# A change to a kernel

A Trainium2 kernel in raw Bass. Each change is traced through the code before it is run; then its result is given, and at the end why.

## The inputs

From the reference program:

~~~python
kernel_name = 'mk_gps_d1_gnn_r32_1caf4e'
~~~

The reference program's inputs, by name, type and shape:

~~~text
x: float32 [3125, 256]
src: int32 [50000]
dst: int32 [50000]
edge_attr_128: float32 [50000, 128]
L0_gnn_W_edge: float32 [128, 256]
L0_gnn_b_edge: float32 [256]
L0_gnn_W1: float32 [256, 256]
L0_gnn_b1: float32 [256]
L0_gnn_W2: float32 [256, 256]
L0_gnn_b2: float32 [256]
L0_gnn_eps: float32 []
L0_gnn_gamma: float32 [256]
L0_gnn_beta: float32 [256]
L0_mix_Wq: float32 [256, 256]
L0_mix_Wkv: float32 [512, 256]
L0_mix_Wproj: float32 [256, 256]
L0_mix_bproj: float32 [256]
L0_ffn_Wr: float32 [256, 8]
L0_ffn_br: float32 [8]
L0_ffn_ln_g: float32 [8, 256]
L0_ffn_ln_b: float32 [8, 256]
L0_ffn_W1: float32 [8, 256, 1024]
L0_ffn_b1: float32 [8, 1024]
L0_ffn_W2: float32 [8, 1024, 256]
L0_ffn_b2: float32 [8, 256]
~~~

## The kernel

This version passes the check below. Parts that the changes do not touch are left out, as marked.

~~~python
import concourse.bass as bass
from concourse import mybir
from contextlib import ExitStack
F32 = mybir.dt.float32
F32R = mybir.dt.float32r
I32 = mybir.dt.int32
ALU = mybir.AluOpType
ACT = mybir.ActivationFunctionType
AX = mybir.AxisListType
PE = mybir.EngineType.PE
DVE = mybir.EngineType.DVE
ACT_ENGINE = mybir.EngineType.Activation
POOL = mybir.EngineType.Pool
P = 128
NODES, DIM = 3125, 256
EDGES, EDGE_DIM = 50000, 128
EXPERTS, HIDDEN = 8, 1024
HEAD_DIM = 32
HALVES = DIM // P
TILE = 125
TILES = NODES // TILE
CHUNK_TILES = 5
CHUNKS = TILES // CHUNK_TILES
GT = 6
GROUP = GT * P
GROUPS = -(-EDGES // GROUP)
# ... lines 27 to 43 left out
W_PIECE = 512
RAWS = 3
STORE_LAG = 6
# ... lines 47 to 57 stand in the diff
assert TAIL <= P and GROUPS % 2 == 0 and SLOTS <= LIST and YS == TOKS and MAIN % TOKS == 0 and MAIN % 2 == 0 and CHUNKS % 2 == 1 and 2 * (TILES + COL_CHUNKS) + 2 == GROUPS == SPLITS + 2
class Chain:
    def __init__(self, eng, sem, base=0):
        self.eng, self.sem, self.base, self.n = eng, sem, base, 0
    def __call__(self, ins):
        self.n += 1
        ins.then_inc(self.sem, 1)
        self.eng.wait_ge(self.sem, self.base + self.n)
def build(nc, a, out):
    with ExitStack() as ctx:
        def sb(name, shape, dt=F32):
            return ctx.enter_context(nc.sbuf_tensor(name, shape, dt))
        def sem(name):
            return ctx.enter_context(nc.semaphore(name))
        node_table = nc.dram_tensor("node_table", [NODES, DIM], F32).ap()
# ... lines 73 to 79 left out
        xs = sb("xs", [P, TILES, DIM])
        work_offset = next_offset()
        work = sb("work", [P, 9216])
        wts_offset = next_offset()
        wts = sb("wts", [P, 10752])
        def view(t, lo, *dims):
            n = 1
            for d in dims:
                n *= d
            v = t[:, lo:lo + n]
            if len(dims) == 2:
                v = v.rearrange("p (a b) -> p a b", b=dims[1])
            if len(dims) == 3:
                v = v.rearrange("p (a b c) -> p a b c", b=dims[1], c=dims[2])
            return v
        ea = view(work, 0, 2, GT, EDGE_DIM)
        xg_work = view(work, 1536, 2, GT, DIM)
# ... lines 97 to 103 stand in the diff
        ob = view(work, 6400, 2, 2 * CHUNK_TILES, P)
        oa = view(work, 0, 2, 2 * CHUNK_TILES, P)
        rt = view(work, 0, 6, TILES, EXPERTS)
        oh = work[:, 5120:5120 + 4 * CHUNK_TILES * LIST].rearrange("p (u s t c) -> p u s t c", u=2, s=2, t=CHUNK_TILES)
        tok = view(work, 0, TOKS, DIM)
        xeT = view(work, 1024, 2, HALVES, P)
        hid = view(work, 1536, 2, HIDDEN)
        ys = view(work, 3584, YS, DIM)
        raw = [wts[:, u * W_PIECE:(u + 1) * W_PIECE] for u in range(RAWS)]
# ... lines 113 to 130 left out
        rel = early[0:GROUPS, 1536:1536 + GROUP]
        src_i = early[0:GROUPS, 2304:2304 + GROUP].bitcast(I32)
        src_f = early[0:GROUPS, 3072:3072 + GROUP]
# ... lines 134 to 136 left out
        relT = sb("relT", [P, GROUPS, GT])
        srcT = sb("srcT", [P, GROUPS, GT], I32)
        idx_cur = sb("idx_cur", [P, GT], I32)
        base_row = sb("base_row", [1, P], I32)
        miss_i = sb("miss_i", [1, 1], I32)
        gstat = sb("gstat", [GROUPS, 4])
        w_edge = sb("w_edge", [P, DIM])
        eaT = sb("eaT", [P, 2, GT, P])
        w1 = sb("w1", [P, HALVES, DIM])
        w2_offset = next_offset()
        w2 = sb("w2", [P, HALVES, DIM])
# ... lines 148 to 151 left out
        wqT = sb("wqT", [P, HALVES, DIM])
        wkvT = sb("wkvT", [P, HALVES, 2 * DIM])
        wpT = sb("wpT", [P, HALVES, DIM])
# ... lines 155 to 160 left out
        b_edge = sb("b_edge", [P, DIM])
        cvec = sb("cvec", [P, 5, HALVES])
        B1, B2, GAMMA, BETA, BPROJ = range(5)
        eps1 = sb("eps1", [P, 1])
# ... lines 165 to 171 left out
        ident = sb("ident", [P, P])
# ... lines 173 to 175 left out
        st = sb("st", [P, TILES, 6])
        ln = sb("ln", [P, 8, TILES])
# ... lines 178 to 207 left out
        bank = [banks[:, i * 512:(i + 1) * 512] for i in range(8)]
        pair01 = banks[:, 0:2 * 512].rearrange("p (b c) -> p b c", b=2)
        eaT_out = pair01[:, :, 0:3 * P]
# ... lines 211 to 216 stand in the diff
        wc_sum = sem("wc_sum")
        wc_ready = sem("wc_ready")
        xw_done = sem("xw_done")
# ... lines 220 to 224 left out
        miss_known = sem("miss_known")
        small_in = sem("small_in")
        ids_in = sem("ids_in")
        pool_chain = sem("pool_chain")
# ... lines 229 to 240 stand in the diff
        tables_ready = sem("tables_ready")
        wT_ready = sem("wT_ready")
        wT_copied = sem("wT_copied")
# ... lines 244 to 298 left out
        x1_stored = [sem(f"x1_stored{c}") for c in range(CHUNKS)]
# ... lines 300 to 340 left out
        block = ctx.enter_context(nc.Block())
        def by_half(b):
            return b[:, 0:HALVES * P].rearrange("p (h c) -> p h c", h=HALVES)[:, :, 0:TILE]
# ... lines 344 to 349 stand in the diff
        def node_rows(dram, sbuf, c):
            d = dram[c * CHUNK_TILES * TILE:(c + 1) * CHUNK_TILES * TILE, :].rearrange("(p t) d -> p (t d)", p=TILE)
            sbuf = sbuf.rearrange("p t d -> p (t d)")
            return [(d[0:DMA_ROWS], sbuf[0:DMA_ROWS]), (d[DMA_ROWS:TILE], sbuf[DMA_ROWS:TILE])]
        def load_edges(sp, g, n, u, fresh):
            if not fresh:
                sp.wait_ge(eaT_ps, n - 1)
            rows = a["edge_attr_128"][bass.ds(g * GROUP, GROUP), :].rearrange("(p j) d -> p (j d)", j=GT)
            sp.dma_start(ea[:, u].rearrange("p j d -> p (j d)"), rows).then_inc(ea_in[u], 16)
        def load_tail(sp, n, u):
            sp.wait_ge(eaT_ps, n - 1)
            sp.dma_start(ea[0:TAIL, u, 0], a["edge_attr_128"][(GROUPS - 1) * GROUP:EDGES, :]).then_inc(ea_in[u], 16)
        def transpose_edges(pe, n, r, u, fresh=False, tiles=GT):
# ... lines 363 to 378 left out
        def embed_tail(pe, n, u):
            pe.wait_ge(eaT_ready, n + 1)
            pe.wait_ge(sums_done, PAIRS * n)
            nc.tensor.matmul(bank[2][:, 0:DIM], eaT[:, u, 0], w_edge[:], start=True, stop=True).then_inc(e_ready, PAIRS)
# ... lines 383 to 440 left out
        def add_nodes(dve, n, r, b, u):
            for q in range(PAIRS):
                dve.wait_ge(e_ready, PAIRS * n + q + 1)
                dve.wait_ge(xg_in[b][q], 32 * (r + 1))
                nc.vector.tensor_tensor(msg[:, u, 2 * q:2 * q + 2],
                                        bank[2 + q][:].rearrange("p (k c) -> p k c", k=2),
                                        xg[b][:, 2 * q:2 * q + 2], ALU.add).then_inc(sums_done, 1)
        def add_window(dve, n, start, mixed, fresh=False):
# ... lines 449 to 453 left out
            nc.vector.tensor_tensor(w, bank[5][:, DIM:2 * DIM].rearrange("p (h c) -> p h c", h=HALVES),
                                    w, ALU.add).then_inc(agg_read, 1)
# ... lines 456 to 473 left out
        def store_split(sp, i):
            e, lo = i // W_PIECES, i % W_PIECES * W_PIECE
            sp.wait_ge(raw_low, i + 1)
            sp.dma_start(split_table[e, :, lo:lo + W_PIECE], raw_hi[i % RAWS][:].bitcast(F32)).then_inc(split_stored[i % RAWS], 16)
            sp.dma_start(split_table[e, :, W_COLS + lo:W_COLS + lo + W_PIECE], raw_lo[i % RAWS][:].bitcast(F32)).then_inc(split_stored[i % RAWS], 16)
        def round_high(act, i):
# ... lines 480 to 482 left out
            nc.scalar.copy(raw_hi[i % RAWS][:], raw[i % RAWS]).then_inc(raw_high, 1)
# ... lines 484 to 491 left out
        def load_biases(sp, e):
            sp.dma_start(bias[:, e % 2, 0:HIDDEN], a["L0_ffn_b1"][e].partition_broadcast(P)).then_inc(bias_in[e % 2], 16)
            sp.dma_start(bias[:, e % 2, HIDDEN:HIDDEN + DIM], a["L0_ffn_b2"][e].partition_broadcast(P)).then_inc(bias_in[e % 2], 16)
        @block.sync
        def _(sp):
            def load_x(c):
                for d, s in node_rows(a["x"], xs[:, c * CHUNK_TILES:(c + 1) * CHUNK_TILES], c):
                    sp.dma_start(s, d).then_inc(x_in[c], 16)
            load_x(0)
            sp.wait_ge(ids_memset, 2)
            for name, t in (("dst", dst_i), ("src", src_i)):
                v = a[name]
# ... lines 504 to 525 stand in the diff
            for t, name in ((ln_g, "L0_ffn_ln_g"), (ln_b, "L0_ffn_ln_b")):
# ... lines 527 to 536 stand in the diff
                load_edges(sp, n, n, n % 2, False)
                with nc.allow_non_contiguous_dma(reason="small columns of constants"):
# ... lines 539 to 545 left out
                if 0 <= c < CHUNKS:
                    for d, s in node_rows(a["x"], xs[:, c * CHUNK_TILES:(c + 1) * CHUNK_TILES], c):
# ... lines 548 to 553 left out
            sp.wait_ge(miss_known, 1)
# ... lines 555 to 580 left out
            sp.wait_ge(y_sum, CHUNKS - 1)
# ... lines 582 to 586 left out
            def weights_there(e):
                sp.wait_ge(bias_in[e % 2], 32 * (e // 2 + 1))
                sp.wait_ge(w_in[e % 2], 16 * (e // 2 + 1))
                sp.sem_inc(w_ready, 1)
            sp.wait_ge(tk_stored, 32 * CHUNKS)
# ... lines 592 to 609 left out
        def _(pool):
            step = Chain(pool, pool_chain)
            nc.gpsimd.iota(iota_i[:], pattern=[[1, P]], base=0, channel_multiplier=0).then_inc(consts_made, 1)
            nc.gpsimd.iota(part_i[:], pattern=[[1, 1]], base=0, channel_multiplier=1).then_inc(consts_made, 1)
            nc.gpsimd.iota(tokid_i[:].rearrange("p (c k) -> p c k", c=CHUNKS), pattern=[[CHUNK_TILES * TILE, CHUNKS], [1, CHUNK_TILES]], base=0,
                           channel_multiplier=CHUNK_TILES).then_inc(consts_made, 1)
            step(nc.gpsimd.memset(ident[:], 0.0))
            nc.gpsimd.affine_select(out=ident[:], in_=ident[:], compare_op=ALU.not_equal, fill=1.0, base=0,
                                    pattern=[[-1, P]], channel_multiplier=1).then_inc(consts_made, 1)
            nc.gpsimd.memset(ones[:], 1.0).then_inc(consts_made, 1)
            nc.gpsimd.memset(wc_rows[:], 0.0).then_inc(consts_made, 1)
            pool.wait_ge(consts_made, 6)
            nc.gpsimd.tensor_copy(turn_route[:, 0:P], ident[:]).then_inc(consts_made, 1)
            nc.gpsimd.tensor_copy(turn_route[:, P + HALVES * EXPERTS:], ident[:]).then_inc(consts_made, 1)
            step(nc.gpsimd.memset(below[:], 1.0))
            nc.gpsimd.affine_select(out=below[:], in_=below[:], compare_op=ALU.is_gt, fill=0.0, base=0,
                                    pattern=[[1, P]], channel_multiplier=-1).then_inc(consts_made, 1)
            step(nc.gpsimd.memset(blocks[:], 0.0))
            for b in range(P // HEAD_DIM):
                s = slice(b * HEAD_DIM, (b + 1) * HEAD_DIM)
                step(nc.gpsimd.memset(blocks[s, s], 1.0))
# ... lines 631 to 640 stand in the diff
                    pool.wait_ge(sums_done, PAIRS * (n - NB + 1))
                for j in range(tiles):
                    pool.indirect_dma_start(out=xg[n % NB][0:rows, j], out_offset=None, in_=node_table,
                                            in_offset=bass.IndirectOffsetOnAxis(ap=srcT[0:rows, n, j:j + 1], axis=0)
                                            ).then_inc(xg_in[n % NB][j // 2], 16)
            pool.wait_ge(miss_known, 1)
            again = pool.value_load(miss_i[0:1, 0:1], min_val=0, max_val=1)
            with pool.If(again > 0):
                with pool.Fori(0, WINDOWS) as w:
                    with pool.Fori(0, GROUPS) as g:
# ... lines 651 to 657 left out
                        pool.sem_inc(pool_passed, 1)
# ... lines 659 to 664 left out
            for c in range(1, CHUNKS):
                pool.wait_ge(y_relu, 2 * c + 2)
                nc.gpsimd.tensor_tensor(y_cur[c], y_cur[c], qT[:, :, c * CHUNK_TILES * TILE:(c + 1) * CHUNK_TILES * TILE],
                                        ALU.add).then_inc(y_sum, 1)
            pool.wait_ge(tk_stored, 32 * CHUNKS)
# ... lines 670 to 672 left out
            def fetch(j, r, u, fresh):
                pool.wait_ge(tok_in[u], 16 * r)
                nc.gpsimd.tensor_copy(tokc[:, u:u + 1], tok_i[:, bass.ds(j, 1)]).then_inc(cur_ready, 1)
# ... lines 676 to 678 left out
                pool.sem_inc(pool_passed, 1)
# ... lines 680 to 682 left out
            def put(j, u, b, fresh=False):
                if not fresh:
                    pool.wait_ge(acc_in, 16 * j)
                nc.gpsimd.tensor_copy(rowc[:, u:u + 1], row_i[:, bass.ds(j, 1)]).then_inc(row_ready, 1)
                pool.wait_ge(row_ready, j + 1)
                pool.wait_ge(y_w, j + 1)
                pool.sem_inc(pool_passed, 1)
                pool.indirect_dma_start(out=out, out_offset=bass.IndirectOffsetOnAxis(ap=rowc[:, u:u + 1], axis=0),
                                        in_=ys[:, b], in_offset=None, bounds_check=NODES - 1, oob_is_err=False,
                                        compute_op=ALU.add).then_inc(acc_in, 16)
# ... lines 693 to 713 left out
        def _(pe):
            pe.wait_ge(consts_made, 12)
            def keep_busy(b, n):
# ... lines 717 to 728 stand in the diff
                if c == 0:
                    pe.wait_ge(wc_ready, 2)
                pe.wait_ge(xT_copied, 3 * c + 3)
                lo = c * CHUNK_TILES * TILE
                for j, (a0, n) in enumerate(((0, SPLIT), (SPLIT, CHUNK_TILES - SPLIT))):
                    first = XROWS - EXPERTS - (j * CHUNKS + c) * EXPERTS
                    for h in range(HALVES):
                        last = nc.tensor.matmul(bank[7][0:XROWS, 0:n * TILE], wc_rows[:, h, first:first + XROWS],
# ... lines 737 to 776 stand in the diff
                if t == 0:
                    pe.wait_ge(miss_known, 1)
                else:
                    pe.wait_ge(mx_qT, t)
                for k in range(HALVES):
                    last = nc.tensor.matmul(bank[6][0:TILE, :], qT[:, k, t * TILE:(t + 1) * TILE], wkvT[:, k], start=(k == 0), stop=(k == 1))
# ... lines 783 to 831 left out
                                                start=(h == 0), stop=(h == 1))
                    last.then_inc(ao_ps, 1)
# ... lines 834 to 840 stand in the diff
                if n + 1 < GROUPS:
                    transpose_group(n + 1)
                if n < GROUPS - 1:
                    embed_edges(pe, n, n % 2, n == 0)
                else:
                    embed_tail(pe, n, n % 2)
# ... lines 847 to 852 stand in the diff
                    aggregate(pe, n - 1, (n - 1) % 2, n == 1)
                if n < 2 * TILES:
# ... lines 855 to 869 left out
            with pe.If(again > 0):
# ... lines 871 to 873 left out
                nc.tensor.transpose(bank[4][:, GT * GROUPS:(GT + 1) * GROUPS], rel[:, 0:P], ident[0:GROUPS, 0:GROUPS]).then_inc(pass_T, 1)
# ... lines 875 to 994 left out
            def slot_down(j, e, fresh):
# ... lines 996 to 1001 left out
                for k in range(HIDDEN // P):
                    if k % 4 == 0:
                        pe.wait_ge(hidT_low, 2 * j + k // 4 + 1)
                    lo = HALVES * HIDDEN + k * DIM
# ... lines 1006 to 1040 left out
            with pe.If(second > 0):
                slots(MAIN, SLOTS - MAIN)
            with pe.Else():
# ... lines 1044 to 1062 stand in the diff
                act.wait_ge(xT_ps, c + 1)
# ... lines 1064 to 1085 stand in the diff
                if t >= 1:
                    act.wait_ge(mx_k, t)
                    act.wait_ge(mx_ctx, t)
                nc.scalar.activation(ek[0:TILE], bank[6][0:TILE, 0:DIM], ACT.Exp).then_inc(mx_kv_out, 1)
                nc.scalar.activation(bank[6][0:TILE, 0:DIM], bank[6][0:TILE, 0:DIM], ACT.Relu).then_inc(mx_kv_out, 1)
                nc.scalar.copy(v_t[0:TILE, :, 0:P], bank[6][0:TILE, DIM:2 * DIM].rearrange("p (h c) -> p h c", h=HALVES)
# ... lines 1092 to 1102 left out
            def copy_attn_w():
                act.wait_ge(attn_w_ps, 2)
                nc.scalar.copy(attn_w[:], bank[7][:].rearrange("p (h c) -> p h c", h=2)).then_inc(attn_w_copied, 1)
# ... lines 1106 to 1116 left out
                                         bias=cvec[:, BPROJ, o:o + 1]).then_inc(ao_ready, 1)
            def copy_group(n):
                if n < GROUPS - 1:
# ... lines 1120 to 1131 stand in the diff
                    else:
                        mix_q(n // 2 - 1)
                if n == DEN0:
# ... lines 1135 to 1150 left out
                if n == 4:
                    act.wait_ge(weights_in, WEIGHT_DMAS * 16)
                    nc.scalar.copy(w1_hi[:], w1[:]).then_inc(w12_high, 1)
                if n == 6:
                    nc.scalar.copy(w2_hi[:], w2[:]).then_inc(w12_high, 1)
# ... lines 1156 to 1166 left out
            def high_h(c, u):
# ... lines 1168 to 1171 left out
                nc.scalar.copy(h_hi[:, u], hT[:, :, c * COLS:(c + 1) * COLS]).then_inc(h_high, 1)
# ... lines 1173 to 1228 left out
            act.wait_ge(tk_ready, CHUNKS)
# ... lines 1230 to 1242 left out
            def slot_high(j, u, fresh):
# ... lines 1244 to 1246 left out
                nc.scalar.copy(xeT_hi[:, u], xeT[:, u]).then_inc(xe_hi, 1)
            def slot_weigh(j, b):
                act.wait_ge(y_b, j + 1)
                nc.scalar.activation(ys[:, b], ys[:, b], ACT.Identity, scale=slot_f[:, 1, bass.ds(j, 1)]).then_inc(y_w, 1)
# ... lines 1251 to 1275 left out
                slots(MAIN, SLOTS - MAIN)
            with act.Else():
                act.nop()
# ... lines 1279 to 1349 stand in the diff
            step(nc.vector.scalar_tensor_tensor(out=span, in0=dst_f, scalar=float(FAR), in1=rel,
                                                op0=ALU.is_lt, op1=ALU.mult))
            nc.vector.tensor_reduce(gstat[:, 1:2], span, AX.X, ALU.max).then_inc(top_ready, 1)
            dve.wait_ge(top_T, 1)
            step(nc.vector.tensor_reduce(gstat[0:1, 3:4], bank[6][0:1, 0:GROUPS], AX.X, ALU.max))
            nc.vector.tensor_scalar(miss_i[:], gstat[0:1, 3:4], float(WINDOW), None, ALU.is_ge).then_inc(miss_known, 1)
            dve.wait_ge(miss_known, 1)
            def mix_h(t):
# ... lines 1358 to 1360 left out
                nc.vector.scalar_tensor_tensor(out=w, in0=qT[:, :, t * TILE:(t + 1) * TILE], scalar=eps1[:], in1=w,
                                               op0=ALU.mult, op1=ALU.add).then_inc(mx_h, 1)
            def h_group(n):
                if n % 2 == 0 and n < 2 * TILES:
                    if n // 2 % CHUNK_TILES == 0:
                        dve.wait_ge(xT_copied, 3 * (n // 2 // CHUNK_TILES + 1))
                    mix_h(n // 2)
            def mix_k(t):
# ... lines 1369 to 1371 left out
                nc.vector.scalar_tensor_tensor(out=k_t[0:TILE], in0=ek[0:TILE], scalar=1.0, in1=bank[6][0:TILE, 0:DIM],
                                               op0=ALU.min, op1=ALU.add).then_inc(mx_k, 1)
            def mix_q(t):
                dve.wait_ge(mx_q_out, 2 * t + 2)
                nc.vector.scalar_tensor_tensor(out=qT[:, :, t * TILE:(t + 1) * TILE], in0=eq[:], scalar=1.0, in1=by_half(bank[6]),
                                               op0=ALU.min, op1=ALU.add).then_inc(mx_qT, 1)
            def mask_context():
                dve.wait_ge(mx_ctx, TILES)
                for h in range(HALVES):
                    c = bank[7][:, h * (P + 2):h * (P + 2) + P + 1]
                    nc.vector.tensor_tensor(ctx_m[:, h], c[:, 0:P], blocks[:], ALU.mult).then_inc(ctx_masked, 1)
# ... lines 1383 to 1389 left out
            def attn_norm(c):
# ... lines 1391 to 1393 left out
                nc.vector.scalar_tensor_tensor(out=qn, in0=dinv[:, c % 2], scalar=1e6,
                                               in1=qT[:, :, c * COLS:(c + 1) * COLS],
                                               op0=ALU.min, op1=ALU.mult).then_inc(qn_ready, 1)
            def windows_from(g):
                return nc.values_load_multi_w_load_instructions(base_row[0:1, g:g + GT], engines=(DVE,), min_val=0,
# ... lines 1399 to 1401 left out
            for n in range(GROUPS):
                if n + 1 < GROUPS:
                    h_group(n + 1)
                last = n == GROUPS - 1
                if n >= 2:
                    add_window(dve, n - 2, starts[(n - 2) % GT], mixed_by(n + 1), n == 2)
                if n >= 2:
                    dve.wait_ge(agg_ready, n - 1)
                if last:
                    mark_tail(dve, n % 2)
                elif n < 2 or n > 2 * TILES:
                    mark_window(dve, n, n % 2)
                else:
                    if n == 2:
# ... lines 1416 to 1435 left out
                if n == 5:
                    dve.wait_ge(w12_high, 1)
                    nc.vector.tensor_tensor(w1_lo[:], w1[:], w1_hi[:].bitcast(F32), ALU.subtract).then_inc(w12_low, 1)
                if n == 7:
                    dve.wait_ge(w12_high, 2)
                    nc.vector.tensor_tensor(w2_lo[:], w2[:], w2_hi[:].bitcast(F32), ALU.subtract).then_inc(w12_low, 1)
# ... lines 1442 to 1449 left out
            with dve.If(again > 0):
                nc.vector.tensor_scalar(rel, rel, float(WINDOW), None, ALU.is_ge).then_inc(pass_tables, 1)
                dve.wait_ge(pass_tables, 1)
                nc.vector.scalar_tensor_tensor(out=rel, in0=dst_f, scalar=float(4 * FAR), in1=rel,
                                               op0=ALU.add, op1=ALU.mult).then_inc(pass_tables, 1)
                dve.wait_ge(pass_tables, 2)
                nc.vector.tensor_scalar(rel, rel, float(4 * FAR), None, ALU.subtract).then_inc(pass_tables, 1)
# ... lines 1457 to 1461 left out
                nc.vector.memset(relT[:, GROUPS - 1], -4.0 * FAR).then_inc(pass_tables, 1)
# ... lines 1463 to 1465 left out
                with dve.Fori(0, WINDOWS) as w:
                    dve.wait_ge(pass_done, w + 1)
                    dve.sem_inc(pass_begun, 1)
# ... lines 1469 to 1514 left out
            nc.vector.tensor_scalar(bns[:, 0], mv[:, :, 1], LN_EPS, None, ALU.add).then_inc(bn_step, 1)
# ... lines 1516 to 1519 left out
            nc.vector.tensor_tensor(bns[:, 3], cvec[:, BETA], bns[:, 0], ALU.subtract).then_inc(bn_step, 1)
            dve.wait_ge(x_again, 32 * CHUNKS)
# ... lines 1522 to 1536 left out
            nc.vector.tensor_tensor(y_cur[0], y_cur[0], qT[:, :, 0:CHUNK_TILES * TILE], ALU.add).then_inc(y_first, 1)
            for c in range(CHUNKS):
                for b, m in enumerate((2, 2, 1)):
# ... lines 1540 to 1543 left out
                    rows = xs[0:TILE, t:t + m].rearrange("p m (h w) -> p m h w", h=HALVES)
                    nc.vector.tensor_tensor(rows, turned, rows, ALU.add).then_inc(x1_ready, 1)
                    nc.vector.tensor_tensor(logits[0:TILE, t:t + m], pair[:, :, P:P + EXPERTS], logits[0:TILE, t:t + m], ALU.add
                                            ).then_inc(lg_added, 1)
                dve.wait_ge(x1_ready, 3 * c + 3)
                for k in range(CHUNK_TILES):
                    t = c * CHUNK_TILES + k
                    last = nc.vector.bn_stats(st[0:TILE, t], xs[0:TILE, t])
# ... lines 1552 to 1558 stand in the diff
            nc.vector.tensor_scalar(L[3], L[3], LN_EPS, None, ALU.add).then_inc(l2_step, 1)
            by_t = lambda v: v.unsqueeze(2).to_broadcast([TILE, TILES, EXPERTS])
            by_e = lambda v: v.unsqueeze(1).to_broadcast([TILE, TILES, EXPERTS])
            lg = logits[0:TILE]
            dve.wait_ge(lg_added, 3 * CHUNKS)
            dve.wait_ge(l2_sd, 1)
            step(nc.vector.tensor_tensor(L[0], L[6], L[7], ALU.mult))
            step(nc.vector.reciprocal(L[4], L[0]))
            nc.vector.scalar_tensor_tensor(out=L[5], in0=L[1], scalar=-0.5, in1=L[4],
                                           op0=ALU.mult, op1=ALU.mult).then_inc(l2_step, 1)
            step(nc.vector.reciprocal(L[3], L[6]))
            step(nc.vector.tensor_tensor(lg, lg, by_t(L[3]), ALU.mult))
            step(nc.vector.tensor_tensor(lg, lg, by_e(br[0:TILE]), ALU.add))
            R, S = rt[0:TILE], rs[0:TILE]
            for s, src in ((0, lg), (1, R[:, 3])):
# ... lines 1574 to 1577 left out
                if s == 1:
                    nc.vector.tensor_tensor(S[:, 2], S[:, 1], S[:, 0], ALU.subtract).then_inc(gate_in, 1)
# ... lines 1580 to 1583 left out
            nc.vector.tensor_tensor(R[:, 2], R[:, 0], R[:, 1], ALU.add).then_inc(cnt_ready, 1)
# ... lines 1585 to 1605 left out
            nc.vector.tensor_tensor(S[:, 5], S[:, 3], S[:, 4], ALU.mult).then_inc(gate_ready, 1)
# ... lines 1607 to 1731 left out
~~~

## The check

Each version is built for the chip and then run in the instruction-level simulator with its race detector on. The run must end, and the outputs must be finite and agree with the reference within bounds. A version can fail by a data race, a semaphore race, a deadlock, NaN or inf, wrong values, a read of memory that it has not written, or a refusal by the build. The simulator fills memory that was never written with NaN and refuses most reads of bytes that still belong to an earlier tile.

## Change 1, to the kernel above

~~~diff
--- before.py
+++ after.py
@@ -47,11 +47,11 @@
 W_PIECES = W_COLS // W_PIECE
 SPLITS = EXPERTS * W_PIECES
 CONST_DMAS = 10
-WEIGHT_DMAS = 7
+WEIGHT_DMAS = 5
 SPLIT = 3
 XROWS = 2 * CHUNKS * EXPERTS
-STAGES = 4
-LEAD = ((0,), (1, 2), (3, 4))
+ROUNDS = ((0, 1), (1, 2), (2, 3), (3, 5))
+BY_POOL = 3
 FAR = 8192
 LN_EPS = 1e-5
 DMA_ROWS = 112
@@ -97,7 +97,7 @@
         xg = [xg_work[:, 0], xg_work[:, 1]]
         msg = view(work, 4608, 2, GT, DIM)
         onehot = view(work, 7680, 2, GT, P)
-        table_stage = view(work, 1536, STAGES * CHUNK_TILES, DIM).rearrange("p (u t) d -> p u t d", u=STAGES)
+        table_stage = [view(t, o, CHUNK_TILES, DIM) for t, o in ((work, 1536), (work, 2816), (work, 4096), (work, 5376), (wts, 0))]
         w_natural = view(work, 7168, 8, DIM)
         z1 = view(work, 0, 2, HALVES, COLS)
         y_cur = [view(work, o, HALVES, CHUNK_TILES * TILE) for o in (0, 1250, 5120, 6370, 7620)]
@@ -211,6 +211,7 @@
         numbers = bank[7][:, 3 * P:4 * P]
         x_in = [sem(f"x_in{c}") for c in range(CHUNKS)]
         consts_in = sem("consts_in")
+        w_edge_in = sem("w_edge_in")
         weights_in = sem("weights_in")
         xT_ps = sem("xT_ps")
         xT_copied = sem("xT_copied")
@@ -229,12 +230,15 @@
         pool_passed = sem("pool_passed")
         consts_made = sem("consts_made")
         dve_chain = sem("dve_chain")
+        stats_ready = sem("stats_ready")
         var_ready = sem("var_ready")
         sd_ready = sem("sd_ready")
         ln_ready = sem("ln_ready")
         xn_ready = sem("xn_ready")
-        rows_ready = sem("rows_ready")
-        rows_stored = [sem(f"rows_stored{i}") for i in range(STAGES)]
+        xn_last = sem("xn_last")
+        rows_pool = sem("rows_pool")
+        rows_dve = sem("rows_dve")
+        rows_stored = sem("rows_stored")
         ids_memset = sem("ids_memset")
         rel_ready = sem("rel_ready")
         ids_T = sem("ids_T")
@@ -344,6 +348,16 @@
         def experts_of(engine, j, n):
             return nc.values_load_multi_w_load_instructions(ej_i[0:1, bass.ds(j + 3, n)], engines=(engine,), min_val=0,
                                                             max_val=EXPERTS - 1)[1]
+        def moments_to_ln(eng, chain, t, n):
+            s = st[0:TILE, bass.ds(t, n)].rearrange("p t s -> p s t")
+            L = ln[0:TILE, :, bass.ds(t, n)]
+            chain(eng.tensor_tensor(L[:, 0], s[:, 1], s[:, 4], ALU.subtract))
+            chain(eng.tensor_tensor(L[:, 1], s[:, 1], s[:, 4], ALU.add))
+            chain(eng.tensor_tensor(L[:, 0], L[:, 0], L[:, 0], ALU.mult))
+            chain(eng.tensor_tensor(L[:, 2], s[:, 2], s[:, 5], ALU.add))
+            chain(eng.scalar_tensor_tensor(out=L[:, 2], in0=L[:, 2], scalar=4.0 / DIM, in1=L[:, 0],
+                                                 op0=ALU.mult, op1=ALU.add))
+            chain(eng.tensor_scalar(L[:, 2], L[:, 2], 0.25, LN_EPS, ALU.mult, ALU.add))
         def by_fives(nodes, c):
             v = nodes[:, :, c * CHUNK_TILES * TILE:(c + 1) * CHUNK_TILES * TILE]
             return v.rearrange("q h (p k) -> q h k p", k=CHUNK_TILES)
@@ -504,22 +518,9 @@
                 full = (GROUPS - 1) * GROUP
                 sp.dma_start(t[0:GROUPS - 1], v[0:full].rearrange("(g e) -> g e", e=GROUP)).then_inc(ids_in, 16)
                 sp.dma_start(t[GROUPS - 1:GROUPS, 0:TAIL], v[full:EDGES].unsqueeze(0)).then_inc(ids_in, 16)
-            load_x(2)
+            load_x(3)
             load_x(4)
-            weights = [
-                (w_natural[:, 0:2], a["L0_mix_Wq"].rearrange("(r p) c -> p r c", p=P)),
-                (w_natural[:, 2:6], a["L0_mix_Wkv"].rearrange("(r p) c -> p r c", p=P)),
-                (w_natural[:, 6:8], a["L0_mix_Wproj"].rearrange("(r p) c -> p r c", p=P)),
-                (w_edge[:], a["L0_gnn_W_edge"]),
-                (w1[:], a["L0_gnn_W1"].rearrange("(k p) c -> p k c", p=P)),
-                (w2[:], a["L0_gnn_W2"].rearrange("(k p) c -> p k c", p=P)),
-                (eps1[:], a["L0_gnn_eps"].partition_broadcast(P)),
-            ]
-            assert len(weights) == WEIGHT_DMAS
-            for s, d in weights:
-                sp.dma_start(s, d).then_inc(weights_in, 16)
             load_edges(sp, 0, 0, 0, True)
-            load_edges(sp, 1, 1, 1, True)
             loads = [(br[:], a["L0_ffn_br"].partition_broadcast(P))]
             for n, name in enumerate(("L0_gnn_b1", "L0_gnn_b2", "L0_gnn_gamma", "L0_gnn_beta", "L0_mix_bproj")):
                 loads.append((cvec[:, n], a[name].rearrange("(h p) -> p h", p=P)))
@@ -527,10 +528,18 @@
                 for h in range(HALVES):
                     loads.append((t[:, :, h], a[name][:, h * P:(h + 1) * P].rearrange("e p -> p e")))
             assert len(loads) == CONST_DMAS
-            for c in range(CHUNKS):
-                sp.wait_ge(rows_ready, c + 1)
-                for d, s in node_rows(node_table, table_stage[:, c % STAGES], c):
-                    sp.dma_start(d, s).then_inc(rows_stored[c % STAGES], 16)
+            for c, ready, n in ((0, rows_pool, 1), (1, rows_pool, 2), (4, rows_dve, 1), (2, rows_pool, 3), (3, rows_dve, 2)):
+                sp.wait_ge(ready, n)
+                for d, s in node_rows(node_table, table_stage[c], c):
+                    sp.dma_start(d, s).then_inc(rows_stored, 16)
+            sp.dma_start(w_edge[:], a["L0_gnn_W_edge"]).then_inc(w_edge_in, 16)
+            sp.dma_start(w_natural[:, 2:6], a["L0_mix_Wkv"].rearrange("(r p) c -> p r c", p=P)).then_inc(weights_in, 16)
+            load_edges(sp, 1, 1, 1, True)
+            sp.dma_start(w_natural[:, 0:2], a["L0_mix_Wq"].rearrange("(r p) c -> p r c", p=P)).then_inc(weights_in, 16)
+            sp.dma_start(w_natural[:, 6:8], a["L0_mix_Wproj"].rearrange("(r p) c -> p r c", p=P)).then_inc(weights_in, 16)
+            sp.dma_start(w1[:], a["L0_gnn_W1"].rearrange("(k p) c -> p k c", p=P)).then_inc(weights_in, 16)
+            sp.dma_start(w2[:], a["L0_gnn_W2"].rearrange("(k p) c -> p k c", p=P)).then_inc(weights_in, 16)
+            sp.wait_ge(rows_stored, 32 * CHUNKS)
             for i in range(RAWS):
                 load_raw(sp, i)
             for n in range(2, GROUPS - 1):
@@ -631,10 +640,27 @@
             nc.gpsimd.memset(tiny[:], 1e-30).then_inc(consts_made, 1)
             nc.gpsimd.memset(qT[:, :, NODES:NODES_PAD], 0.0).then_inc(consts_made, 1)
             nc.gpsimd.memset(v_t[:], 1.0).then_inc(consts_made, 1)
+            def moments(r):
+                lo, hi = ROUNDS[r]
+                pool.wait_ge(stats_ready, r + 1)
+                moments_to_ln(nc.gpsimd, step, lo * CHUNK_TILES, (hi - lo) * CHUNK_TILES)
+                pool.sem_inc(var_ready, 1)
+            def add_bias(c):
+                if c == 0:
+                    pool.wait_ge(small_in, 48)
+                pool.wait_ge(xn_ready, CHUNK_TILES * (c + 1))
+                nc.gpsimd.tensor_tensor(table_stage[c][0:TILE], xs[0:TILE, c * CHUNK_TILES:(c + 1) * CHUNK_TILES],
+                                        b_edge[0:TILE].unsqueeze(1).to_broadcast([TILE, CHUNK_TILES, DIM]), ALU.add
+                                        ).then_inc(rows_pool, 1)
+            for r in range(3):
+                moments(r)
+            add_bias(0)
+            moments(3)
+            for c in range(1, BY_POOL):
+                add_bias(c)
             nc.gpsimd.memset(hT[:], 0.0).then_inc(h_zero, 1)
-            for u in range(STAGES):
-                pool.wait_ge(rows_stored[u], 32 * len(range(u, CHUNKS, STAGES)))
-            pool.wait_ge(tables_ready, 5)
+            pool.wait_ge(rows_stored, 32 * CHUNKS)
+            pool.wait_ge(tables_ready, 2)
             for n in range(GROUPS):
                 rows, tiles = (P, GT) if n < GROUPS - 1 else (TAIL, 1)
                 if n >= NB:
@@ -717,12 +743,19 @@
                 for i in range(n):
                     nc.tensor.matmul(bank[b][:, 0:P], ones[:], ones[:], start=True, stop=True)
             def x_transpose(c):
-                pe.wait_ge(xn_ready, CHUNK_TILES * (c + 1))
-                pe.wait_ge(xT_copied, 3 * c)
+                if c < CHUNKS - 1:
+                    pe.wait_ge(xn_ready, CHUNK_TILES * (c + 1))
+                else:
+                    pe.wait_ge(xn_last, CHUNK_TILES)
+                if c == 1:
+                    pe.wait_ge(wc_ready, 1)
+                    pe.wait_ge(tables_ready, 2)
+                if c >= 2:
+                    pe.wait_ge(xT_copied, 3 * (c - 1))
                 for k in range(CHUNK_TILES):
                     for h in range(HALVES):
                         o = ((k % 2) * HALVES + h) * TILE
-                        last = nc.tensor.transpose(bank[k // 2][:, o:o + TILE],
+                        last = nc.tensor.transpose(bank[3 * (c % 2) + k // 2][:, o:o + TILE],
                                                    xs[0:TILE, c * CHUNK_TILES + k, h * P:(h + 1) * P], ident[0:TILE, 0:TILE])
                 last.then_inc(xT_ps, 1)
             def x_route(c):
@@ -737,40 +770,46 @@
                                                 qT[:, h, lo + a0 * TILE:lo + (a0 + n) * TILE], start=(c == 0 and j == 0 and h == 0),
                                                 stop=(c == CHUNKS - 1), skip_group_check=True)
                 last.then_inc(xw_done, 1)
-            pe.wait_ge(small_in, 32)
+            pe.wait_ge(small_in, 48)
             for k in range(HALVES):
                 last = nc.tensor.matmul(bank[3][:, 0:EXPERTS], ones[:], wr[:, k], start=(k == 0), stop=(k == 1))
             last.then_inc(wc_sum, 1)
             keep_busy(0, 16)
             pe.wait_ge(rel_ready, 1)
-            nc.tensor.transpose(bank[6][0:1, 0:GROUPS], gstat[:, 0:1], ident[0:GROUPS, 0:GROUPS])
-            for j in range(GT):
-                nc.tensor.transpose(bank[4][:, j * GROUPS:(j + 1) * GROUPS], rel[:, j:GROUP:GT], ident[0:GROUPS, 0:GROUPS])
-            nc.tensor.transpose(bank[4][:, GT * GROUPS:(GT + 1) * GROUPS], rel[:, 0:P], ident[0:GROUPS, 0:GROUPS])
             for j in range(GT):
                 nc.tensor.transpose(bank[5][:, j * GROUPS:(j + 1) * GROUPS], src_f[:, j:GROUP:GT], ident[0:GROUPS, 0:GROUPS])
             nc.tensor.transpose(bank[5][:, GT * GROUPS:(GT + 1) * GROUPS], src_f[:, 0:P], ident[0:GROUPS, 0:GROUPS]).then_inc(ids_T, 1)
             x_transpose(0)
+            x_transpose(1)
             x_route(0)
-            x_transpose(1)
             x_transpose(2)
             x_route(1)
-            pe.wait_ge(weights_in, WEIGHT_DMAS * 16)
-            pe.wait_ge(tables_ready, 5)
-            for rb in range(8):
-                for k in range(HALVES):
-                    if rb < 2:
-                        o = bank[3][:, k * 256 + rb * P:k * 256 + (rb + 1) * P]
-                    elif rb < 6:
-                        o = bank[4 + k][:, (rb - 2) * P:(rb - 1) * P]
-                    else:
-                        o = bank[6][:, k * 256 + (rb - 6) * P:k * 256 + (rb - 5) * P]
-                    last = nc.tensor.transpose(o, w_natural[:, rb, k * P:(k + 1) * P], ident[:])
-            last.then_inc(wT_ready, 1)
             x_transpose(3)
             x_route(2)
             x_transpose(4)
             x_route(3)
+            pe.wait_ge(xT_copied, 3 * (CHUNKS - 1))
+            pe.wait_ge(rel_ready, 2)
+            nc.tensor.transpose(bank[5][0:1, 0:GROUPS], gstat[:, 0:1], ident[0:GROUPS, 0:GROUPS])
+            for j in range(GT):
+                nc.tensor.transpose(bank[6][:, j * GROUPS:(j + 1) * GROUPS], rel[:, j:GROUP:GT], ident[0:GROUPS, 0:GROUPS])
+            nc.tensor.transpose(bank[6][:, GT * GROUPS:(GT + 1) * GROUPS], rel[:, 0:P], ident[0:GROUPS, 0:GROUPS]).then_inc(ids_T, 1)
+            def turn_weights():
+                pe.wait_ge(weights_in, WEIGHT_DMAS * 16)
+                pe.wait_ge(miss_known, 1)
+                for rb in range(2, 6):
+                    for k in range(HALVES):
+                        last = nc.tensor.transpose(bank[5 + k][:, (rb - 2) * P:(rb - 1) * P], w_natural[:, rb, k * P:(k + 1) * P],
+                                                   ident[:])
+                last.then_inc(wT_ready, 1)
+                pe.wait_ge(wT_copied, 2)
+                for rb in range(2):
+                    for i in range(2):
+                        for k in range(HALVES):
+                            last = nc.tensor.transpose(bank[5 + i][:, k * 256 + rb * P:k * 256 + (rb + 1) * P],
+                                                       w_natural[:, 6 * i + rb, k * P:(k + 1) * P], ident[:])
+                last.then_inc(wT_ready, 1)
+                pe.wait_ge(wT_copied, 4)
             def transpose_group(n):
                 transpose_edges(pe, n, n // 2, n % 2, n == 0, GT if n < GROUPS - 1 else 1).then_inc(eaT_ps, 1)
             def mix_kv(t):
@@ -834,7 +873,7 @@
             pe.wait_ge(xT_copied, 3 * CHUNKS)
             transpose_group(0)
             x_route(4)
-            pe.wait_ge(wT_copied, 4)
+            pe.wait_ge(w_edge_in, 16)
             for n in range(GROUPS):
                 if n >= 2:
                     turn_window(pe, n - 2)
@@ -847,6 +886,7 @@
                 if n == 0:
                     pe.wait_ge(top_ready, 1)
                     nc.tensor.transpose(bank[6][0:1, 0:GROUPS], gstat[:, 1:2], ident[0:GROUPS, 0:GROUPS]).then_inc(top_T, 1)
+                    turn_weights()
                 if n == DEN0:
                     attn_weights()
                 if n >= 1:
@@ -1044,19 +1084,21 @@
                 pe.nop()
         @block.scalar
         def _(act):
+            for c in (1, 2):
+                for d, s in node_rows(a["x"], xs[:, c * CHUNK_TILES:(c + 1) * CHUNK_TILES], c):
+                    act.dma_start(s, d).then_inc(x_in[c], 16)
             act.dma_start(b_edge[:], a["L0_gnn_b_edge"].partition_broadcast(P)).then_inc(small_in, 16)
             with nc.allow_non_contiguous_dma(reason="small columns of constants"):
                 act.dma_start(wr[:], a["L0_ffn_Wr"].rearrange("(k p) e -> p k e", p=P)).then_inc(small_in, 16)
-            for c in (1, 3):
-                for d, s in node_rows(a["x"], xs[:, c * CHUNK_TILES:(c + 1) * CHUNK_TILES], c):
-                    act.dma_start(s, d).then_inc(x_in[c], 16)
-            act.wait_ge(consts_made, 12)
-            def normalise_x(r, chunks):
-                lo, hi = chunks[0] * CHUNK_TILES, (chunks[-1] + 1) * CHUNK_TILES
+            act.dma_start(eps1[:], a["L0_gnn_eps"].partition_broadcast(P)).then_inc(small_in, 16)
+            nc.scalar.preload_act_table(ACT.Sqrt)
+            def normalise_x(r):
+                lo, hi = ROUNDS[r]
+                tiles = slice(lo * CHUNK_TILES, hi * CHUNK_TILES)
                 act.wait_ge(var_ready, r + 1)
-                nc.scalar.activation(ln[0:TILE, 3, lo:hi], ln[0:TILE, 2, lo:hi], ACT.Sqrt).then_inc(sd_ready, 1)
+                nc.scalar.activation(ln[0:TILE, 3, tiles], ln[0:TILE, 2, tiles], ACT.Sqrt).then_inc(sd_ready, 1)
                 act.wait_ge(ln_ready, r + 1)
-                for t in range(lo, hi):
+                for t in range(lo * CHUNK_TILES, (lo + 1) * CHUNK_TILES):
                     nc.scalar.activation(xs[0:TILE, t], xs[0:TILE, t], ACT.Identity, bias=ln[0:TILE, 5, t:t + 1],
                                          scale=ln[0:TILE, 4, t:t + 1]).then_inc(xn_ready, 1)
             def copy_xT(c):
@@ -1064,22 +1106,15 @@
                 for b, m in enumerate((2, 2, 1)):
                     t = c * CHUNK_TILES + 2 * b
                     nc.scalar.copy(qT[:, :, t * TILE:(t + m) * TILE].rearrange("p h (m c) -> p h m c", m=m),
-                                   bank[b][:, 0:m * HALVES * TILE].rearrange("p (m h c) -> p h m c", m=m, h=HALVES)
+                                   bank[3 * (c % 2) + b][:, 0:m * HALVES * TILE].rearrange("p (m h c) -> p h m c", m=m, h=HALVES)
                                    ).then_inc(xT_copied, 1)
-            normalise_x(0, LEAD[0])
+            for r in range(3):
+                normalise_x(r)
             copy_xT(0)
-            normalise_x(1, LEAD[1])
-            copy_xT(1)
-            normalise_x(2, LEAD[2])
-            copy_xT(2)
-            act.wait_ge(wT_ready, 1)
-            nc.scalar.copy(wqT[:], bank[3][:].rearrange("p (k c) -> p k c", k=2)).then_inc(wT_copied, 1)
-            for k in range(2):
-                nc.scalar.copy(wkvT[:, k], bank[4 + k][:]).then_inc(wT_copied, 1)
-            nc.scalar.copy(wpT[:], bank[6][:].rearrange("p (k c) -> p k c", k=2)).then_inc(wT_copied, 1)
-            for c in range(3, CHUNKS):
+            normalise_x(3)
+            for c in range(1, CHUNKS):
                 copy_xT(c)
-            act.wait_ge(xn_ready, TILES)
+            act.wait_ge(xn_ready, TILES - CHUNK_TILES)
             nc.scalar.preload_act_table(ACT.Exp)
             def mix_kv(t):
                 act.wait_ge(mx_kv, t + 1)
@@ -1120,12 +1155,21 @@
                     copy_edges(act, n, n % 2, n < 2)
                 else:
                     copy_tail(act, n, n % 2)
+            def copy_weights():
+                act.wait_ge(wT_ready, 1)
+                for k in range(2):
+                    nc.scalar.copy(wkvT[:, k], bank[5 + k][:]).then_inc(wT_copied, 1)
+                act.wait_ge(wT_ready, 2)
+                for t, b in ((wqT, 5), (wpT, 6)):
+                    nc.scalar.copy(t[:], bank[b][:].rearrange("p (k c) -> p k c", k=2)).then_inc(wT_copied, 1)
             copy_group(0)
             act.wait_ge(xw_done, CHUNKS)
             nc.scalar.copy(xw[:], bank[7][0:XROWS, 0:SPLIT * TILE]).then_inc(xw_copied, 1)
             for n in range(GROUPS):
                 if n + 1 < GROUPS:
                     copy_group(n + 1)
+                if n == 0:
+                    copy_weights()
                 if 1 <= n <= 2 * TILES:
                     if n % 2 == 1:
                         mix_kv(n // 2)
@@ -1279,71 +1323,71 @@
         @block.vector
         def _(dve):
             step = Chain(dve, dve_chain)
-            def moments_to_ln(chain, t, n):
-                s = st[0:TILE, bass.ds(t, n)].rearrange("p t s -> p s t")
-                L = ln[0:TILE, :, bass.ds(t, n)]
-                chain(nc.vector.tensor_tensor(L[:, 0], s[:, 1], s[:, 4], ALU.subtract))
-                chain(nc.vector.tensor_tensor(L[:, 1], s[:, 1], s[:, 4], ALU.add))
-                chain(nc.vector.tensor_tensor(L[:, 0], L[:, 0], L[:, 0], ALU.mult))
-                chain(nc.vector.tensor_tensor(L[:, 2], s[:, 2], s[:, 5], ALU.add))
-                chain(nc.vector.scalar_tensor_tensor(out=L[:, 2], in0=L[:, 2], scalar=4.0 / DIM, in1=L[:, 0],
-                                                     op0=ALU.mult, op1=ALU.add))
-                chain(nc.vector.tensor_scalar(L[:, 2], L[:, 2], 0.25, LN_EPS, ALU.mult, ALU.add))
             nc.vector.memset(dst_i, FAR).then_inc(ids_memset, 1)
             nc.vector.memset(src_i, 0).then_inc(ids_memset, 1)
-            def norm_of_x(r, chunks):
-                lo, n = chunks[0] * CHUNK_TILES, len(chunks) * CHUNK_TILES
-                for c in chunks:
-                    dve.wait_ge(x_in[c], 32)
-                    for t in range(c * CHUNK_TILES, (c + 1) * CHUNK_TILES):
-                        last = nc.vector.bn_stats(st[0:TILE, t], xs[0:TILE, t])
-                step(last)
-                moments_to_ln(step, lo, n)
-                dve.sem_inc(var_ready, 1)
+            def stats_of(c):
+                dve.wait_ge(x_in[c], 32)
+                for t in range(c * CHUNK_TILES, (c + 1) * CHUNK_TILES):
+                    last = nc.vector.bn_stats(st[0:TILE, t], xs[0:TILE, t])
+                return last
+            def scale_of(r):
+                lo, n = ROUNDS[r][0] * CHUNK_TILES, (ROUNDS[r][1] - ROUNDS[r][0]) * CHUNK_TILES
                 dve.wait_ge(sd_ready, r + 1)
                 step(nc.vector.reciprocal(ln[0:TILE, 4, lo:lo + n], ln[0:TILE, 3, lo:lo + n]))
                 nc.vector.scalar_tensor_tensor(out=ln[0:TILE, 5, lo:lo + n], in0=ln[0:TILE, 1, lo:lo + n], scalar=-0.5,
                                                in1=ln[0:TILE, 4, lo:lo + n], op0=ALU.mult, op1=ALU.mult).then_inc(ln_ready, 1)
+            def normalise_x(c):
+                dve.wait_ge(ln_ready, len(ROUNDS))
+                for t in range(c * CHUNK_TILES, (c + 1) * CHUNK_TILES):
+                    nc.vector.tensor_scalar(xs[0:TILE, t], xs[0:TILE, t], ln[0:TILE, 4, t:t + 1], ln[0:TILE, 5, t:t + 1],
+                                            ALU.mult, ALU.add).then_inc(xn_last, 1)
             def add_bias(c):
-                dve.wait_ge(xn_ready, CHUNK_TILES * (c + 1))
-                if c >= STAGES:
-                    dve.wait_ge(rows_stored[c % STAGES], 32)
-                nc.vector.tensor_tensor(table_stage[0:TILE, c % STAGES], xs[0:TILE, c * CHUNK_TILES:(c + 1) * CHUNK_TILES],
+                if c < CHUNKS - 1:
+                    dve.wait_ge(xn_ready, CHUNK_TILES * (c + 1))
+                else:
+                    dve.wait_ge(xn_last, CHUNK_TILES)
+                nc.vector.tensor_tensor(table_stage[c][0:TILE], xs[0:TILE, c * CHUNK_TILES:(c + 1) * CHUNK_TILES],
                                         b_edge[0:TILE].unsqueeze(1).to_broadcast([TILE, CHUNK_TILES, DIM]), ALU.add
-                                        ).then_inc(rows_ready, 1)
-            norm_of_x(0, LEAD[0])
+                                        ).then_inc(rows_dve, 1)
+            stats_of(0).then_inc(stats_ready, 1)
+            scale_of(0)
+            stats_of(1).then_inc(stats_ready, 1)
+            stats_of(2).then_inc(stats_ready, 1)
+            dve.wait_ge(ids_in, 64)
+            nc.vector.tensor_copy(src_f, src_i).then_inc(rel_ready, 1)
+            scale_of(1)
+            stats_of(3)
+            scale_of(2)
+            stats_of(4).then_inc(stats_ready, 1)
+            tail = slice((GT + 1) * GROUPS - 1, (GT + 1) * GROUPS)
+            dve.wait_ge(ids_T, 1)
+            nc.vector.tensor_copy(srcT[:], bank[5][:, 0:GT * GROUPS].rearrange("p (j g) -> p g j", j=GT)
+                                  ).then_inc(tables_ready, 1)
+            dve.wait_ge(tables_ready, 1)
+            nc.vector.tensor_copy(srcT[:, GROUPS - 1, 0:1], bank[5][:, tail]).then_inc(tables_ready, 1)
+            scale_of(3)
+            normalise_x(4)
+            dve.wait_ge(small_in, 48)
+            add_bias(4)
+            add_bias(3)
             dve.wait_ge(wc_sum, 1)
             dve.wait_ge(consts_made, 12)
             nc.vector.scalar_tensor_tensor(out=wc, in0=bank[3][:, 0:EXPERTS].unsqueeze(1).to_broadcast([P, HALVES, EXPERTS]),
                                            scalar=-1.0 / DIM, in1=wr[:], op0=ALU.mult, op1=ALU.add).then_inc(wc_ready, 1)
             dve.wait_ge(wc_ready, 1)
             nc.vector.tensor_copy(wc_rows[:, :, XROWS - EXPERTS:XROWS], wc).then_inc(wc_ready, 1)
-            dve.wait_ge(ids_in, 64)
             step(nc.vector.tensor_copy(dst_f, dst_i))
             step(nc.vector.tensor_reduce(gstat[:, 0:1], dst_f, AX.X, ALU.min))
             step(nc.vector.tensor_scalar(gstat[:, 0:1], gstat[:, 0:1], 0.0, float(NODES - 1), ALU.max, ALU.min))
             step(nc.vector.tensor_scalar(rel, dst_f, gstat[:, 0:1], None, ALU.subtract))
-            step(nc.vector.tensor_copy(src_f, src_i))
             nc.vector.memset(gstat[:, 2:3], 0.0).then_inc(rel_ready, 1)
-            norm_of_x(1, LEAD[1])
-            dve.wait_ge(small_in, 32)
-            add_bias(0)
             step(nc.vector.tensor_copy(iota_f[:], iota_i[:]))
-            dve.wait_ge(ids_T, 1)
-            tail = slice((GT + 1) * GROUPS - 1, (GT + 1) * GROUPS)
-            nc.vector.tensor_copy(srcT[:], bank[5][:, 0:GT * GROUPS].rearrange("p (j g) -> p g j", j=GT)
+            dve.wait_ge(ids_T, 2)
+            nc.vector.tensor_copy(relT[:], bank[6][:, 0:GT * GROUPS].rearrange("p (j g) -> p g j", j=GT)
                                   ).then_inc(tables_ready, 1)
-            nc.vector.tensor_copy(relT[:], bank[4][:, 0:GT * GROUPS].rearrange("p (j g) -> p g j", j=GT)
-                                  ).then_inc(tables_ready, 1)
-            nc.vector.tensor_copy(base_row[:, 0:GROUPS], bank[6][0:1, 0:GROUPS]).then_inc(tables_ready, 1)
-            dve.wait_ge(tables_ready, 3)
-            nc.vector.tensor_copy(srcT[:, GROUPS - 1, 0:1], bank[5][:, tail]).then_inc(tables_ready, 1)
-            nc.vector.tensor_copy(relT[:, GROUPS - 1, 0:1], bank[4][:, tail]).then_inc(tables_ready, 1)
-            norm_of_x(2, LEAD[2])
-            for c in range(1, CHUNKS - 1):
-                add_bias(c)
-            add_bias(CHUNKS - 1)
-            dve.wait_ge(weights_in, WEIGHT_DMAS * 16)
+            nc.vector.tensor_copy(base_row[:, 0:GROUPS], bank[5][0:1, 0:GROUPS]).then_inc(tables_ready, 1)
+            dve.wait_ge(tables_ready, 4)
+            nc.vector.tensor_copy(relT[:, GROUPS - 1, 0:1], bank[6][:, tail]).then_inc(tables_ready, 1)
             step(nc.vector.tensor_scalar(eps1[:], eps1[:], 1.0, None, ALU.add))
             step(nc.vector.tensor_copy(part_f[:], part_i[:]))
             step(nc.vector.tensor_copy(tokid[:], tokid_i[:]))
@@ -1552,7 +1596,7 @@
                 last.then_inc(x1_stats, 1)
             dve.wait_ge(x1_stats, CHUNKS)
             L = [ln[0:TILE, k] for k in range(8)]
-            moments_to_ln(step, 0, TILES)
+            moments_to_ln(nc.vector, step, 0, TILES)
             step(nc.vector.reciprocal(L[3], L[2]))
             step(nc.vector.scalar_tensor_tensor(out=L[3], in0=L[2], scalar=LN_EPS, in1=L[3],
                                                 op0=ALU.subtract, op1=ALU.mult))
~~~

### Trace

1. The hunks, in order.
- Constants: `WEIGHT_DMAS` 7→5; `STAGES`/`LEAD` give way to `ROUNDS` and `BY_POOL`.
- `table_stage` becomes five views: work 1536, 2816, 4096, 5376 and wts 0.
- Semaphores: new `w_edge_in`, `stats_ready`, `xn_last`, `rows_pool`, `rows_dve`; one `rows_stored`.
- `moments_to_ln` takes an engine.
- SP: new load order; node table rows stored as 0, 1, 4, 2, 3; weights loaded after those stores.
- Pool: moments, bias for chunks 0 to 2, `rows_stored` 160, `tables_ready` 2.
- PE: x transposes alternate banks 0-2 and 3-5; id transposes split over banks 5 and 6; weight transposes move into `turn_weights()` in trip n=0, after `top_T`.
- ACT: loads x chunks 1 and 2 and eps1; normalises 0 to 3; `copy_weights()` at n=0.
- DVE: stats, scales, chunk 4 normalised, bias 4 and 3, tables reordered, wait on `weights_in` gone.

2. Do the round counts match? DVE increments `stats_ready` after chunks 0, 1, 2 and 4, giving 4. Pool waits r+1, and `ROUNDS[3]` = (3, 5) needs stats 3 and 4. The fourth increment follows both in DVE's FIFO. Pool's `step` waits on every moment instruction before `pool.sem_inc(var_ready, 1)`. ACT's Sqrt covers tiles 15:25, and its Identity loop covers only 15:20. `xn_ready` ends at 20 = `TILES - CHUNK_TILES`. DVE makes tiles 20:25 and `xn_last` reaches 5. The counts agree.

3. Can the start-up cycle lock? DVE `scale_of(0)` needs ACT Sqrt 0, which needs Pool moments 0, which needs stats 0. ACT stops at `copy_xT(0)` for `xT_ps` 1. PE reaches `x_transpose(0)` after `small_in` 48 (three ACT DMAs), `rel_ready` 1 (the src_f copy, before `scale_of(1)`) and `xn_ready` 5. DVE at `ids_T` 1 needs only the src_f transposes, which come first on PE. Pool's `add_bias(0)` needs `xn_ready` 5, then moments(3) feeds `scale_of(3)`. PE `x_transpose(1)` needs `wc_ready` 1, which DVE gives after `add_bias(3)`. That needs `xn_ready` 20, from ACT after `copy_xT(0)`. PE has already passed `x_transpose(0)`, so the chain is acyclic.

4. Are the x banks reused safely? c=1 writes banks 3, 4, 5. Bank 3 held the wr sum, read by DVE before `wc_ready` 1. Bank 5 held srcT, read by `tables_ready` 2. c=2 returns to banks 0-2 after `xT_copied` 3; c=3 to 3-5 after 6; c=4 after 9. Then `xT_copied` 12 precedes the gstat transpose into bank 5, and bank 6 receives rel. DVE reads both under `ids_T` 2. Edge group 0 waits for 15.

5. Node table stores. SP waits for rows_pool 1, 2, 3 and rows_dve 1, 2; Pool makes 0, 1, 2 and DVE makes 4 then 3, matching the order. Ten DMAs of 16 make 160 = 32*5, the full count. Stage 4 in wts columns 0:1280 overlaps raw 0 to 2, but SP waits for 160 before `load_raw`. Could `early` sit on those columns? Its placement is left out. `dst_f` is still read in the `again` branch, after the raw pieces have been refilled, which argues against an alias with the raw columns. The printed lines do not settle more.

6. Other consumers. `eps1` is incremented by DVE after `dve.wait_ge(small_in, 48)`. The w_edge operand is guarded by `w_edge_in` 16. The five `weights_in` DMAs are Wkv, Wq, Wproj, w1, w2, and every printed wait asks for the full 80. The Pool arithmetic is fp32 in SBUF. Its `scalar_tensor_tensor` takes an immediate; the Trainium skill does not say whether Pool refuses that form, so a small risk remains.

7. ACT lost `consts_made` 12. Its first v_t write follows `mx_kv`, incremented by PE, which waited for 12. The qT padding at NODES onward is disjoint from the copied columns. This closes.

8. The weight transposes moved, so how long must `w_natural` live? It is `view(work, 7168, 8, DIM)`, columns 7168:9216. The neighbours are `msg = view(work, 4608, 2, GT, DIM)`, with slot 1 at 6144:7680, and `onehot = view(work, 7680, 2, GT, P)`, with slot 0 at 7680:8448 and slot 1 at 8448:9216. Both overlap it: onehot slot 0 covers row blocks 2, 3 and 4, and slot 1 covers blocks 5, 6 and 7.

9. msg slot 1 first. `add_nodes` for n=1 waits for `e_ready` at PAIRS+1. PE gives that in trip 1, after `turn_weights()` of trip 0 has ended on `wT_copied` 4. That write is ordered.

10. Onehot slot 0 next. In the old code PE passed `wT_copied` 4 before its loop and then issued `top_T`. DVE waited for `top_T` 1 before its loop, so its first onehot write came after all weight transposes. In the new code PE issues `top_T` and only then `turn_weights()`, which starts with `weights_in` 80 and `miss_known` 1.

11. Run DVE from there. It waits for `top_T` 1, writes miss_i, increments `miss_known`, waits for it and enters the loop. At n=0: `h_group(1)` does nothing, since 1 is odd; there is no `add_window`; there is no `agg_ready` wait, since n<2; then `mark_window(dve, 0, 0)`. At n=1 it calls `mark_window(dve, 1, 1)`. The removed `dve.wait_ge(weights_in, WEIGHT_DMAS * 16)` was DVE's last tie to the weight DMAs as well. No printed DVE line waits for `wT_ready` or `wT_copied`.

12. Same moment on the other side: PE has just been released by `miss_known` 1 and begins reading `w_natural[:, 2]` at 7680:7936, if the DMAs have landed. SP's Wkv load writes 7680:8704. DVE's marks write 7680:8448 with nothing ordering them against the PE reads. Engines share no order without a semaphore. The body of `mark_window` and a few lines before the DVE loop are left out. The old order did not need a wait there, but an unseen one could close this.

13. Are banks 5 and 6 in `turn_weights` themselves safe? DVE reads base_row and relT, and the bank 6 maximum, before `miss_known` 1. The second round overwrites after `wT_copied` 2. Aggregation and mix_kv follow `wT_copied` 4. No conflict appears.

14. Weighing. The start-up order, bank rotation and store counts hold. The fault met first is the onehot write over live `w_natural`, unordered against the PE transposes; wrong projection weights would follow, but the race detector should speak first. The remaining doubts are an unseen wait in `mark_window`, which would give a pass, and a refusal of the Pool form. The forecast is a data race on work columns 7680 and up.

Verdict before the run: it fails with a data race (chance of passing: 29 in 100).

### Result

The version was refused by the build.

~~~text
ValueError: I-822: Engine Pool is invalid for TensorScalarPtr instruction. Must be DVE. A scalar_tensor_tensor runs only on the Vector engine (DVE), and the compiler refuses the program. Use nc.vector.scalar_tensor_tensor
  line 618, in build: @block.gpsimd
  line 656, in _: moments(r)
  line 646, in moments: moments_to_ln(nc.gpsimd, step, lo * CHUNK_TILES, (hi - lo) * CHUNK_TILES)
  line 358, in moments_to_ln: chain(eng.scalar_tensor_tensor(out=L[:, 2], in0=L[:, 2], scalar=4.0 / DIM, in1=L[:, 0],
~~~

## Trying a fix

Step 6 left this as a doubt. The message says Pool cannot run TensorScalarPtr, the instruction behind `scalar_tensor_tensor`. `moments(r)` passes `nc.gpsimd` as `eng`, so the fifth chained call of `moments_to_ln` is built on Pool; the change set this off by moving the moments there. The repair must supply L[:, 2] * (4.0 / DIM) + L[:, 0] in forms other than the refused one: a multiply, then an add, both chained. This keeps the moments on Pool. No other printed Pool line uses the form. The build stopped before the ordering fault of steps 10 to 12 could show: DVE's first marks overwrite `w_natural` while `turn_weights()` reads it. A DVE wait for `wT_ready` 2, after `miss_known`, covers both rounds of reads and, through PE's wait, the weight DMAs.

~~~diff
--- before.py
+++ after.py
@@ -356,6 +356,6 @@
             chain(eng.tensor_tensor(L[:, 0], L[:, 0], L[:, 0], ALU.mult))
             chain(eng.tensor_tensor(L[:, 2], s[:, 2], s[:, 5], ALU.add))
-            chain(eng.scalar_tensor_tensor(out=L[:, 2], in0=L[:, 2], scalar=4.0 / DIM, in1=L[:, 0],
-                                                 op0=ALU.mult, op1=ALU.add))
+            chain(eng.tensor_scalar(L[:, 2], L[:, 2], 4.0 / DIM, None, ALU.mult))
+            chain(eng.tensor_tensor(L[:, 2], L[:, 2], L[:, 0], ALU.add))
             chain(eng.tensor_scalar(L[:, 2], L[:, 2], 0.25, LN_EPS, ALU.mult, ALU.add))
         def by_fives(nodes, c):
@@ -1399,4 +1399,5 @@
             nc.vector.tensor_scalar(miss_i[:], gstat[0:1, 3:4], float(WINDOW), None, ALU.is_ge).then_inc(miss_known, 1)
             dve.wait_ge(miss_known, 1)
+            dve.wait_ge(wT_ready, 2)
             def mix_h(t):
                 if t >= 2:
~~~

The two plain operations give the same sum, and `Chain` counts the extra step by itself. PE reaches `turn_weights()` without a DVE loop result, and ACT copies between its rounds after `copy_group(1)`, so the new wait should not lock. Left are a refusal of Pool's `tensor_scalar`, an alias of `early` with the new stage in wts, and a left-out line that depends on the old order. A pass is somewhat more likely than not. Chance of passing: 66 in 100.

The patched version passed the check.

The pass confirms that the build takes the plain multiply and add on Pool and that the added wait does not lock; the patched version was not run on a chip. The refusal is cured. No run tested the `wT_ready` wait alone, so the need for it is not proven. It gives up an overlap: count 1 would free slot 0 of `onehot`, and only slot 1 needs count 2. The late DVE call gains one chained instruction.

## Why change 1 failed

A `scalar_tensor_tensor` runs only on the Vector engine, by the build's own message, and an immediate scalar does not exempt it. Before the change the line named `nc.vector` in a helper local to the DVE block, and that engine name protected it. The second fault was not shown by a run; its rule is that a writer on one engine needs a semaphore after the last reader on another.

On a chip. The build refuses this version, so no program exists and nothing reaches a chip.

The trace in hindsight. Step 6 reached the deciding instruction and called the doubt "a small risk". Every printed `scalar_tensor_tensor` of the passing kernel is on `nc.vector`, while its printed Pool compute is `tensor_tensor`, `tensor_copy`, `memset`, `iota` and `affine_select`. The new engine and opcode pair was untried, and a build refusal comes before any race, so step 14 ranked the two in the wrong order. Pool's `tensor_scalar` was untried as well, and the patched version shows that the build takes it.

The second fault, of steps 8 to 12, holds on recount of its columns: `onehot` slot 0 at 7680:8448 lies over row blocks 2 to 4 of `w_natural`, whose transposes had moved behind `top_T`. The patched version closes it with `dve.wait_ge(wT_ready, 2)` before the DVE loop. No version was run with the refusal gone and without that wait, and the body of `mark_window` is left out, so the race is only likely. Step 11 goes too far in one phrase: the removed `weights_in` wait was not DVE's last tie to the weight DMAs, since its `w12_high` waits at n=5 and n=7 still follow ACT's wait on `weights_in`. Those come too late to order the first marks.

To carry over. When a helper of Vector instructions is given an engine argument and called for Pool, check each opcode in it against what that engine accepts before tracing any order. Treat `scalar_tensor_tensor` on Pool as a build refusal, even with an immediate scalar.
